# Slot for the second batch's context tile, and the pace of that batch's projections

A Trainium2 kernel in Tile, reviewed for correctness before it was run.

## The reference

~~~python
import numpy as np
import jax
import jax.numpy as jnp
def _softmax(x, axis=-1):
    return jax.nn.softmax(x, axis=axis)
def _gelu(x):
    return jax.nn.gelu(x, approximate=True)
def _silu(x):
    return jax.nn.silu(x)
def _sigmoid(x):
    return jax.nn.sigmoid(x)
def _layernorm(x, axis=-1, eps=1e-05):
    m = jnp.mean(x, axis=axis, keepdims=True)
    v = jnp.var(x, axis=axis, keepdims=True)
    return (x - m) / jnp.sqrt(v + eps)
def _scatter_add(tgt, idx, src, axis=0):
    return tgt.at[idx].add(src)
def _segment_sum(src, seg, n):
    return jax.ops.segment_sum(src, seg, n)
kernel_name = 'mk_flamingo_gated_d1_seqx_r4_439fe1'
def setup_inputs(seed: int=0):
    np.random.seed(seed)
    _w = jnp.asarray
    def _rec_inputs():
        import jax
        import jax.numpy as jnp
        _rk = jax.random.key(seed)
        x = -0.0002928 + 1 * jax.random.normal(jax.random.fold_in(_rk, 1), (8, 256, 512), jnp.float32)
        _lenS = 256 - jax.random.randint(jax.random.fold_in(_rk, 7), (8,), 0, max(1, 256 // 4) + 1, jnp.int32)
        _lenS2 = 256 - jax.random.randint(jax.random.fold_in(_rk, 8), (8,), 0, max(1, 256 // 4) + 1, jnp.int32)
        _ctx_2048P = jax.random.normal(jax.random.fold_in(_rk, 11), (8, 16, 512), jnp.float32)
        _ctx_2048c = jax.random.dirichlet(jax.random.fold_in(_rk, 511), 0.3 * jnp.ones((16,), jnp.float32), (8, 256))
        _ctx_2048t = jnp.einsum('bsk,bkd->bsd', _ctx_2048c, _ctx_2048P)
        _ctx_2048t = _ctx_2048t * jax.lax.rsqrt(jnp.mean(jnp.square(_ctx_2048t)) + 1e-12) * 0.953939
        ctx_2048 = -1.39393e-06 + 0.999914 * (_ctx_2048t + 0.3 * jax.random.normal(jax.random.fold_in(_rk, 611), (8, 256, 512), jnp.float32))
        _g = jax.random.normal(jax.random.fold_in(_rk, 9001), (2, 1), jnp.float32)
        _g = jnp.sign(_g) * jnp.maximum(jnp.abs(_g), 1.0) + (_g == 0) * 1.0
        g_xattn = _g[0]
        g_ffn = _g[1]
        return (x, ctx_2048, g_xattn, g_ffn)
    x, ctx_2048, g_xattn, g_ffn = _rec_inputs()
    def _L0_xattn_setup():
        import jax, jax.numpy as jnp
        import numpy as np
        HID = 512
        H = 32
        HK = 8
        G = H // HK
        D = HID // H
        T = 256
        W_ATT = 64
        W_SSM = 64
        def _heads(x, n):
            B, Tt, _ = x.shape
            return x.reshape(B, Tt, n, D).transpose(0, 2, 1, 3)
        def _attend(q, k, v):
            pos = jnp.arange(T)
            rel = pos[None, :] - pos[:, None]
            slopes = jnp.power(2.0, -8.0 * jnp.arange(H, dtype=jnp.float32) / H)
            alibi = slopes[:, None, None] * rel.astype(jnp.float32)
            bias = jnp.concatenate([alibi, alibi], axis=-1)
            delta = -rel
            ssm_mask = (delta >= 0) & (delta < W_SSM)
            att_mask = (delta >= 0) & (delta < W_ATT)
            mask = jnp.concatenate([ssm_mask, att_mask], axis=-1)
            scores = jnp.einsum('bhqd,bhkd->bhqk', q, k) / np.sqrt(D).astype(np.float32)
            scores = scores + bias[None]
            scores = jnp.where(mask[None, None], scores, -jnp.inf)
            wei = jax.nn.softmax(scores, axis=-1)
            return jnp.einsum('bhqk,bhkd->bhqd', wei, v)
        key = jax.random.key(seed)
        ks = jax.random.split(key, 8)
        s = lambda fan_in: 1.0 / np.sqrt(fan_in)
        return {'hidden_states': jax.random.normal(ks[0], (2, T, HID), jnp.float32), 'ssm_states': jax.random.normal(ks[1], (2, T, HID), jnp.float32), 'Wq': jax.random.normal(ks[2], (2 * HID, HID), jnp.float32) * s(2 * HID), 'Wk': jax.random.normal(ks[3], (HID, HK * D), jnp.float32) * s(HID), 'Wv': jax.random.normal(ks[4], (HID, HK * D), jnp.float32) * s(HID), 'Wsk': jax.random.normal(ks[5], (HID, HK * D), jnp.float32) * s(HID), 'Wsv': jax.random.normal(ks[6], (HID, HK * D), jnp.float32) * s(HID), 'Wo': jax.random.normal(ks[7], (HID, HID), jnp.float32) * s(HID)}
    _L0_xattn_all = _L0_xattn_setup()
    _L0_xattn_in = {k: v for k, v in _L0_xattn_all.items() if k in ('Wq', 'Wk', 'Wv', 'Wsk', 'Wsv', 'Wo')}
    del _L0_xattn_all
    def _L0_ffn_setup():
        import jax, jax.numpy as jnp
        import numpy as np
        H = 512
        I = 256
        K = 8
        E = 128
        TOPK = 4
        EPS = 1e-08
        key = jax.random.key(seed)
        ks = jax.random.split(key, 10)
        s = 0.02
        return {'x': jax.random.normal(ks[0], (4, 512, H), jnp.float32), 'w_router': jax.random.normal(ks[1], (H, E), jnp.float32) * s, 'w_gate': jax.random.normal(ks[2], (H, K * I), jnp.float32) * s, 'w_up': jax.random.normal(ks[3], (H, K * I), jnp.float32) * s, 'w_down': jax.random.normal(ks[4], (I, H), jnp.float32) * s, 'amplitudes': jax.random.normal(ks[5], (E, K, 2), jnp.float32) * 0.1, 'expert_scale': jnp.ones((E,), jnp.float32), 'shared_w_gate': jax.random.normal(ks[6], (H, 2 * I), jnp.float32) * s, 'shared_w_up': jax.random.normal(ks[7], (H, 2 * I), jnp.float32) * s, 'shared_w_down': jax.random.normal(ks[8], (2 * I, H), jnp.float32) * s}
    _L0_ffn_all = _L0_ffn_setup()
    _L0_ffn_in = {k: v for k, v in _L0_ffn_all.items() if k in ('w_router', 'w_gate', 'w_up', 'w_down', 'amplitudes', 'expert_scale', 'shared_w_gate', 'shared_w_up', 'shared_w_down')}
    del _L0_ffn_all
    return {'x': x, 'ctx_2048': ctx_2048, 'g_xattn': g_xattn, 'g_ffn': g_ffn, 'L0_xattn_Wq': _L0_xattn_in['Wq'], 'L0_xattn_Wk': _L0_xattn_in['Wk'], 'L0_xattn_Wv': _L0_xattn_in['Wv'], 'L0_xattn_Wsk': _L0_xattn_in['Wsk'], 'L0_xattn_Wsv': _L0_xattn_in['Wsv'], 'L0_xattn_Wo': _L0_xattn_in['Wo'], 'L0_ffn_w_router': _L0_ffn_in['w_router'], 'L0_ffn_w_gate': _L0_ffn_in['w_gate'], 'L0_ffn_w_up': _L0_ffn_in['w_up'], 'L0_ffn_w_down': _L0_ffn_in['w_down'], 'L0_ffn_amplitudes': _L0_ffn_in['amplitudes'], 'L0_ffn_expert_scale': _L0_ffn_in['expert_scale'], 'L0_ffn_shared_w_gate': _L0_ffn_in['shared_w_gate'], 'L0_ffn_shared_w_up': _L0_ffn_in['shared_w_up'], 'L0_ffn_shared_w_down': _L0_ffn_in['shared_w_down']}
def reference(x, ctx_2048, g_xattn, g_ffn, L0_xattn_Wq, L0_xattn_Wk, L0_xattn_Wv, L0_xattn_Wsk, L0_xattn_Wsv, L0_xattn_Wo, L0_ffn_w_router, L0_ffn_w_gate, L0_ffn_w_up, L0_ffn_w_down, L0_ffn_amplitudes, L0_ffn_expert_scale, L0_ffn_shared_w_gate, L0_ffn_shared_w_up, L0_ffn_shared_w_down):
    import jax
    import jax.numpy as jnp
    def _L0_xattn_ref(hidden_states, ssm_states, Wq, Wk, Wv, Wsk, Wsv, Wo):
        import jax, jax.numpy as jnp
        import numpy as np
        HID = 512
        H = 32
        HK = 8
        G = H // HK
        D = HID // H
        T = 256
        W_ATT = 64
        W_SSM = 64
        def _heads(x, n):
            B, Tt, _ = x.shape
            return x.reshape(B, Tt, n, D).transpose(0, 2, 1, 3)
        def _attend(q, k, v):
            pos = jnp.arange(T)
            rel = pos[None, :] - pos[:, None]
            slopes = jnp.power(2.0, -8.0 * jnp.arange(H, dtype=jnp.float32) / H)
            alibi = slopes[:, None, None] * rel.astype(jnp.float32)
            bias = jnp.concatenate([alibi, alibi], axis=-1)
            delta = -rel
            ssm_mask = (delta >= 0) & (delta < W_SSM)
            att_mask = (delta >= 0) & (delta < W_ATT)
            mask = jnp.concatenate([ssm_mask, att_mask], axis=-1)
            scores = jnp.einsum('bhqd,bhkd->bhqk', q, k) / np.sqrt(D).astype(np.float32)
            scores = scores + bias[None]
            scores = jnp.where(mask[None, None], scores, -jnp.inf)
            wei = jax.nn.softmax(scores, axis=-1)
            return jnp.einsum('bhqk,bhkd->bhqd', wei, v)
        B = hidden_states.shape[0]
        q = _heads(jnp.concatenate([ssm_states, hidden_states], axis=-1) @ Wq, H)
        k = _heads(hidden_states @ Wk, HK)
        v = _heads(hidden_states @ Wv, HK)
        ssm_k = _heads(ssm_states @ Wsk, HK)
        ssm_v = _heads(ssm_states @ Wsv, HK)
        rep = lambda x: jnp.repeat(x, G, axis=1)
        kcat = jnp.concatenate([rep(ssm_k), rep(k)], axis=2)
        vcat = jnp.concatenate([rep(ssm_v), rep(v)], axis=2)
        o = _attend(q, kcat, vcat)
        o = o.transpose(0, 2, 1, 3).reshape(B, T, HID)
        return o @ Wo
    def _L0_ffn_ref(x, w_router, w_gate, w_up, w_down, amplitudes, expert_scale, shared_w_gate, shared_w_up, shared_w_down):
        import jax, jax.numpy as jnp
        import numpy as np
        H = 512
        I = 256
        K = 8
        E = 128
        TOPK = 4
        EPS = 1e-08
        B, S, _ = x.shape
        T = B * S
        xt = x.reshape(T, H)
        probs = jax.nn.softmax(xt @ w_router, axis=-1)
        topk_p, topk_idx = jax.lax.top_k(probs, TOPK)
        topk_w = topk_p / (jnp.sum(topk_p, axis=-1, keepdims=True) + EPS)
        gate = (xt @ w_gate).reshape(T, K, I)
        up = (xt @ w_up).reshape(T, K, I)
        basis = jax.nn.silu(gate) * up
        p = amplitudes[..., 0] ** 2 + amplitudes[..., 1] ** 2
        mix = p / (jnp.sum(p, axis=-1, keepdims=True) + EPS)
        mix_sel = mix[topk_idx]
        mixed = jnp.einsum('tek,tki->tei', mix_sel, basis)
        down = jnp.einsum('tei,ih->teh', mixed, w_down)
        coeff = topk_w * expert_scale[topk_idx]
        out = jnp.einsum('teh,te->th', down, coeff)
        shared = jax.nn.silu(xt @ shared_w_gate) * (xt @ shared_w_up) @ shared_w_down
        out = out + shared
        return out.reshape(B, S, H)
    x = x + jnp.tanh(g_xattn[0]) * _L0_xattn_ref(_layernorm(x, axis=-1), ctx_2048, L0_xattn_Wq, L0_xattn_Wk, L0_xattn_Wv, L0_xattn_Wsk, L0_xattn_Wsv, L0_xattn_Wo)
    x = x + jnp.tanh(g_ffn[0]) * _L0_ffn_ref(_layernorm(x, axis=-1), L0_ffn_w_router, L0_ffn_w_gate, L0_ffn_w_up, L0_ffn_w_down, L0_ffn_amplitudes, L0_ffn_expert_scale, L0_ffn_shared_w_gate, L0_ffn_shared_w_up, L0_ffn_shared_w_down)
    return x
_drawn_inputs = setup_inputs
def setup_inputs(seed=0):
    import zlib
    import numpy as np
    out = dict(_drawn_inputs(seed))
    spreads = {'L0_ffn_expert_scale': (1.0, 0.6)}
    factors = {'L0_ffn_w_router': 8.0,
     'L0_ffn_w_gate': 4.714,
     'L0_ffn_w_up': 4.611,
     'L0_ffn_w_down': 4.605,
     'L0_ffn_amplitudes': 8.0,
     'L0_ffn_shared_w_gate': 2.822,
     'L0_ffn_shared_w_up': 2.763,
     'L0_ffn_shared_w_down': 2.768}
    for name, (base, spread) in spreads.items():
        noise = np.random.default_rng([zlib.crc32(name.encode()), seed]).standard_normal(out[name].shape)
        drawn = base * np.exp(spread * noise) if base else spread * noise
        out[name] = jnp.asarray(drawn.astype(out[name].dtype))
    for name, factor in factors.items():
        out[name] = (out[name] * factor).astype(out[name].dtype)
    return out
~~~

## The kernel before

This version passed the check below.

~~~python
from contextlib import ExitStack
from math import prod
import concourse.bass as bass
import concourse.tile as tile
from concourse import mybir
from concourse._compat import with_exitstack
from concourse.masks import make_identity
F32 = mybir.dt.float32
I32 = mybir.dt.int32
AF = mybir.ActivationFunctionType
ALU = mybir.AluOpType
AX = mybir.AxisListType
P = 128
B, T, HID = 8, 256, 512
NT = T // P
NC = HID // P
H, HK, D = 32, 8, 16
G = H // HK
NPAIR = HK // 2
Q = 32
NB = T // Q
NW = 3
WIN = 64
COLS = 2 * NW * Q
NK, I = 8, 256
E, TOPK = 128, 4
SI = 512
NSI = SI // P
LN_EPS, EPS = 1e-5, 1e-8
MASKED = 1e32
@with_exitstack
def gated_block(
    ctx: ExitStack,
    tc: tile.TileContext,
    x: bass.AP,
    context_t: bass.AP,
    g_xattn: bass.AP,
    g_ffn: bass.AP,
    wq: bass.AP,
    wk: bass.AP,
    wv: bass.AP,
    wsk: bass.AP,
    wsv: bass.AP,
    wo: bass.AP,
    w_router: bass.AP,
    w_gate: bass.AP,
    w_up: bass.AP,
    w_down: bass.AP,
    amplitudes: bass.AP,
    expert_scale: bass.AP,
    sw_gate: bass.AP,
    sw_up: bass.AP,
    sw_down: bass.AP,
    out: bass.AP,
):
    nc = tc.nc
    const = ctx.enter_context(tc.tile_pool(name="const", bufs=1))
    one = ctx.enter_context(tc.tile_pool(name="one", bufs=1))
    two = ctx.enter_context(tc.tile_pool(name="two", bufs=2))
    three = ctx.enter_context(tc.tile_pool(name="three", bufs=3))
    four = ctx.enter_context(tc.tile_pool(name="four", bufs=4))
    small = ctx.enter_context(tc.tile_pool(name="small", bufs=4))
    PS = bass.MemoryType.PSUM
    ps_sc = ctx.enter_context(tc.tile_pool(name="ps_sc", bufs=4, space=PS))
    ps_one = ctx.enter_context(tc.tile_pool(name="ps_one", bufs=1, space=PS))
    ps_gu = ctx.enter_context(tc.tile_pool(name="ps_gu", bufs=1, space=PS))
    sums = ctx.enter_context(
        tc.tile_pool(name="sums", bufs=1, space=bass.MemoryType.DRAM)
    )
    turns = [0]
    def next_bank(name):
        turns[0] += 1
        return ps_gu.tile([P, 2, T], F32, tag=f"gu{turns[0] % 3}", name=name)
    queue = []
    given = [-1.0]
    now = [0.0]
    GAP = 0.007
    def hold():
        me = object()
        queue.append(me)
        while queue[0] is not me or now[0] < given[0] + GAP:
            yield 0.4
    def give():
        queue.pop(0)
        given[0] = now[0]
    loaded = {}
    def load(b):
        xt = three.tile([P, NT, HID], F32, tag="x", name=f"x_{b}")
        nc.sync.dma_start(xt, x[b].rearrange("(t p) d -> p t d", p=P))
        return xt
    def load_context(b):
        ctT = one.tile([P, NC, T], F32, tag="sT" if b == 1 else "ctT", name=f"ctT_{b}")
        nc.sync.dma_start(ctT, context_t[b].rearrange("(c p) t -> p c t", p=P))
        return ctT
    def weight(src, rows, cols, name, eng):
        t = const.tile([P, rows // P, cols], F32, tag=name, name=name)
        eng.dma_start(t, src.rearrange("(c p) n -> p c n", p=P))
        return t
    x_0 = three.tile([P, NT, HID], F32, tag="x", name="x_0")
    ctT_0 = load_context(0)
    wsk_sb = weight(wsk, HID, HK * D, "wsk", nc.scalar)
    for t in range(NT):
        nc.sync.dma_start(x_0[:, t, :], x[0, t * P : (t + 1) * P, :])
    loaded[0] = x_0, ctT_0
    wq_sb = const.tile([P, 2 * NC, HID], F32, tag="wq", name="wq")
    for half, eng in enumerate((nc.scalar, nc.sync)):
        if half:
            wk_sb = weight(wk, HID, HK * D, "wk", nc.scalar)
        eng.dma_start(
            wq_sb[:, half * NC : (half + 1) * NC, :],
            wq[half * HID : (half + 1) * HID].rearrange("(c p) n -> p c n", p=P),
        )
    wsv_sb = weight(wsv, HID, HK * D, "wsv", nc.scalar)
    wv_sb = weight(wv, HID, HK * D, "wv", nc.sync)
    loaded[1] = load(1), load_context(1)
    ident = const.tile([P, P], F32, tag="ident", name="ident")
    make_identity(nc, ident)
    neghalf = const.tile([P, NT], F32, tag="neghalf", name="neghalf")
    nc.gpsimd.memset(neghalf, -0.5)
    def norm(xt, tiles, name):
        n = len(tiles)
        stats = small.tile([P, NT, 6], F32, tag="stats", name=f"st_{name}")
        mv = small.tile([P, NT, 2], F32, tag="mv", name=f"mv_{name}")
        for j, t in enumerate(tiles):
            nc.vector.bn_stats(stats[:, j, :], xt[:, t, :])
            nc.vector.bn_aggr(mv[:, j, :], stats[:, j, :])
        veps = small.tile([P, NT], F32, tag="veps", name=f"ve_{name}")
        nc.vector.tensor_scalar(veps[:, :n], mv[:, :n, 1], LN_EPS, None, op0=ALU.add)
        rstd = small.tile([P, NT], F32, tag="rstd", name=f"rs_{name}")
        nc.gpsimd.tensor_tensor(rstd[:, :n], veps[:, :n], neghalf[:, :n], ALU.pow)
        def normed():
            xns = []
            for j, t in enumerate(tiles):
                xn = two.tile([P, HID], F32, tag="xn", name=f"xn_{name}_{t}")
                nc.vector.tensor_scalar(
                    xn, xt[:, t, :], mv[:, j, 0:1], rstd[:, j : j + 1],
                    op0=ALU.subtract, op1=ALU.mult,
                )
                xns.append(xn)
            return xns
        return normed
    def transposed(dst, src, t, name, bank):
        pt = bank([P, NC, P], f"tr_{name}_{t}")
        for c in range(NC):
            nc.tensor.transpose(pt[:, c, :], src[:, c * P : (c + 1) * P], ident)
        return lambda: nc.scalar.copy(dst[:, :, t * P : (t + 1) * P], pt)
    first_normed = [norm(loaded[0][0], [t], f"a0_{t}")()[0] for t in range(NT)]
    rows_i = const.tile([P, 1], I32, tag="rows_i", name="rows_i")
    nc.gpsimd.iota(rows_i, pattern=[[0, 1]], base=0, channel_multiplier=1)
    odd_i = const.tile([P, 1], I32, tag="odd_i", name="odd_i")
    nc.vector.tensor_scalar(
        odd_i, rows_i, D, D.bit_length() - 1, op0=ALU.bitwise_and, op1=ALU.logical_shift_right
    )
    kmask = const.tile([P, 2], F32, tag="kmask", name="kmask")
    nc.vector.tensor_copy(kmask[:, 1:2], odd_i)
    nc.vector.tensor_scalar(
        kmask[:, 0:1], kmask[:, 1:2], -1.0, 1.0, op0=ALU.mult, op1=ALU.add
    )
    dist = three.tile([P, NPAIR, COLS], F32, tag="pr", name="dist")[:, 0, : NW * Q]
    slope = const.tile([P, 1], F32, tag="slope", name="slope")
    for g in range(G):
        d = dist[g * Q : (g + 1) * Q, :]
        nc.gpsimd.iota(
            d, pattern=[[-1, NW * Q]], base=WIN, channel_multiplier=1,
            allow_small_or_imprecise_dtypes=True,
        )
        nc.gpsimd.affine_select(
            out=d, in_=d, compare_op=ALU.is_ge, fill=MASKED, base=WIN,
            pattern=[[-1, NW * Q]], channel_multiplier=1,
        )
        nc.gpsimd.affine_select(
            out=d, in_=d, compare_op=ALU.is_ge, fill=MASKED, base=-1,
            pattern=[[1, NW * Q]], channel_multiplier=-1,
        )
        nc.gpsimd.memset(slope[g * Q : (g + 1) * Q, :], 2.0 ** (-8.0 * g / H))
    nbias = const.tile([P, HK, NW * Q], F32, tag="nbias", name="nbias")
    for kv in range(HK):
        nc.gpsimd.tensor_scalar(
            nbias[:, kv], dist, slope, 2.0 ** (-8.0 * G * kv / H), op0=ALU.mult, op1=ALU.mult
        )
    vpad = const.tile([P, NT * 2, (2 * HK + 1) * D], F32, tag="vpad", name="vpad")
    nc.gpsimd.memset(vpad.rearrange("p a n -> p (a n)"), 0.0)
    vbd = const.tile([P, P // Q, NT * 2, HK, 2 * D], F32, tag="vbd", name="vbd")
    gates = const.tile([P, 2], F32, tag="gates", name="gates")
    tg = const.tile([P, 2], F32, tag="tg", name="tg")
    wo_sb = const.tile([P, 2, 2, HID], F32, tag="wo", name="wo")
    mix = const.tile([E, NK], F32, tag="mix", name="mix")
    later = {}
    def other_weights():
        nc.sync.dma_start(gates[:, 0:1], g_xattn.partition_broadcast(P))
        nc.sync.dma_start(gates[:, 1:2], g_ffn.partition_broadcast(P))
        wo_v = wo.rearrange("(c kg r) n -> c r kg n", c=4, kg=4)
        for c in range(4):
            nc.sync.dma_start(
                wo_sb[c * 32 : (c + 1) * 32].rearrange("r kh gp n -> r (kh gp) n"), wo_v[c]
            )
        amp = const.tile([E, NK, 2], F32, tag="amp", name="amp")
        nc.sync.dma_start(amp, amplitudes)
        escale = const.tile([E, 1], F32, tag="escale", name="escale")
        nc.sync.dma_start(escale, expert_scale.rearrange("(e o) -> e o", o=1))
        later["wr"] = weight(w_router, HID, E, "wr", nc.sync)
        return amp, escale
    def feed_forward_weights():
        for i in range(2):
            for g in range(1, 5):
                load_gu(i, g)
        later["wd"] = weight(w_down, I, HID, "wd", nc.sync)
        later["sd"] = weight(sw_down[SI // 2 :], SI // 2, HID, "sd", nc.sync)
    def coefficients(amp, escale):
        nc.scalar.activation(tg, gates, AF.Tanh)
        psq = const.tile([E, NK, 2], F32, tag="psq", name="psq")
        nc.gpsimd.tensor_tensor(psq, amp, amp, ALU.mult)
        nc.gpsimd.tensor_tensor(mix, psq[:, :, 0], psq[:, :, 1], ALU.add)
        msum = const.tile([E, 1], F32, tag="msum", name="msum")
        nc.vector.tensor_reduce(msum, mix, AX.X, ALU.add)
        nc.vector.tensor_scalar(msum, msum, EPS, None, op0=ALU.add)
        mrec = const.tile([E, 1], F32, tag="mrec", name="mrec")
        nc.vector.reciprocal(mrec, msum)
        nc.vector.tensor_scalar(mix, mix, mrec, escale, op0=ALU.mult, op1=ALU.mult)
        nc.vector.tensor_scalar(mix, mix, 0.5, None, op0=ALU.mult)
    wgu = {}
    PIECES = NK + 2
    HALF = HID // 2
    scratch = {
        (k, g): sums.tile([P, 2, I], F32, tag=f"s{k}_{g}", name=f"s{k}_{g}")
        for k in range(NK)
        for g in range(1, 5)
    }
    def load_gu(i, g):
        b, k = divmod(i, PIECES)
        if b >= B or (k >= NK and g > 2):
            return
        wgu[i, g] = ts = [
            two.tile([P, 2, I], F32, tag=f"w{g}{j}", name=f"w{g}{j}_{i}")
            for j in range(1 if g == 3 else 2)
        ]
        if k >= NK:
            for half in range(2):
                nc.sync.dma_start(ts[half], (sw_gate if g == 1 else sw_up)[k - NK, half])
            return
        if g != 3 or b == 0:
            nc.sync.dma_start(ts[0], (w_gate, w_gate, w_up, w_up)[g - 1][k, int(g in (2, 4))])
        if b > 0:
            nc.sync.dma_start(ts[-1], scratch[k, g])
    def load_down(b, ic):
        wgu[b, "sd", ic] = t = two.tile([P, 2, I], F32, tag="w30", name=f"sd_{b}_{ic}")
        nc.sync.dma_start(t.rearrange("p c n -> p (c n)"), sw_down[ic * P : (ic + 1) * P, :])
    def after(i, g):
        b, k = divmod(i, PIECES)
        if g < 3:
            load_gu(i + 2, g)
        elif k < NK - 2:
            load_gu(i + 2, g)
        elif g == 3:
            load_down(b, k - (NK - 2))
        else:
            load_gu((b + 1) * PIECES + k - NK + 2, g)
    AFTER, BEFORE = 1.8, 0.8
    projected = {}
    ready = set()
    def project_first():
        xt, ctT = loaded[0]
        xnT = two.tile([P, NC, T], F32, tag="xo", name="xnT_0")
        kT = two.tile([P, 2, 2, T], F32, tag="kT", name="kT_0")
        qT = two.tile([P, NB, G, Q], F32, tag="qT", name="qT_0")
        tiles = [slice(t * P, (t + 1) * P) for t in range(NT)]
        def early(name, parts):
            bank = ps_sc.tile([P, 512], F32, tag="sc", name=name)
            return bank.rearrange("p (a n) -> p a n", a=parts)
        def keys(pk, s, cols):
            w_sb, src = ((wsk_sb, ctT), (wk_sb, xnT))[s]
            for c in range(NC):
                nc.tensor.matmul(
                    pk[:, s, cols], lhsT=w_sb[:, c, :], rhs=src[:, c, cols],
                    start=(c == 0), stop=(c == NC - 1),
                )
        def put_keys(pk, s, cols):
            for par in range(2):
                nc.scalar.activation(
                    kT[:, par, s, cols], pk[:, s, cols], AF.Copy, scale=kmask[:, par : par + 1]
                )
        def queries(pq, g, cols, cs):
            for c in cs:
                nc.tensor.matmul(
                    pq, lhsT=wq_sb[:, c, g * P : (g + 1) * P],
                    rhs=(ctT if c < NC else xnT)[:, c % NC, cols],
                    start=(c == 0), stop=(c == 2 * NC - 1),
                )
        def put_queries(pq, g, t):
            blocks = slice(t * NB // NT, (t + 1) * NB // NT)
            nc.scalar.activation(
                qT[:, blocks, g, :], pq.rearrange("p (b q) -> p b q", q=Q), AF.Copy, scale=-0.25
            )
        pk = early("pk_0", 2)
        keys(pk, 0, slice(0, T))
        pqs = [next_bank(f"pq_0_{g}")[:, 0, :P] for g in range(G - 1)]
        pqs.append(ps_one.tile([P, P], F32, tag="one", name="pq_0_3"))
        for g in range(G):
            queries(pqs[g], g, tiles[0], range(NC))
        put_keys(pk, 0, slice(0, T))
        transposed(xnT, first_normed[0], 0, "x0", lambda shape, name: early(name, NC))()
        keys(pk, 1, tiles[0])
        for g in range(G):
            queries(pqs[g], g, tiles[0], range(NC, 2 * NC))
        put_keys(pk, 1, tiles[0])
        for g in range(G):
            put_queries(pqs[g], g, 0)
        projected[0] = kT, qT
        yield 0.0
        evict = transposed(
            xnT, first_normed[1], 1, "x0",
            lambda shape, name: next_bank(name).rearrange("p t (a n) -> p (t a) n", n=P),
        )
        yield 0.5
        evict()
        pk = next_bank("pk_0_1")
        keys(pk, 1, tiles[1])
        yield 0.6
        put_keys(pk, 1, tiles[1])
        pv = next_bank("pv_0").rearrange("p t (s n) -> p t s n", s=2)
        for t in range(NT):
            for s, (w_sb, src) in enumerate(((wsv_sb, ctT), (wv_sb, xnT))):
                for c in range(NC):
                    nc.tensor.matmul(
                        pv[:, t, s, :], lhsT=src[:, c, tiles[t]], rhs=w_sb[:, c, :],
                        start=(c == 0), stop=(c == NC - 1),
                    )
            yield 1.0
        put_values(pv)
        ready.add("values")
        for g in range(G):
            pq = next_bank(f"pq_0_{g}_1")[:, 0, :P]
            queries(pq, g, tiles[1], range(2 * NC))
            yield 1.0
            put_queries(pq, g, 1)
    def put_values(pv):
        nc.scalar.copy(
            vpad[:, :, D:].rearrange("p a (k r) -> p a k r", r=2 * D)[:, :, :, :D],
            pv.rearrange("p t s (k d) -> p (t s) k d", d=D),
        )
    def project(b):
        def own():
            yield from hold()
        def bank(shape, name):
            return ps_one.tile(shape, F32, tag="one", name=name)
        free = give
        if b > 1:
            while b > 2 and b - 3 not in stored:
                yield 0.5
            loaded[b] = load(b), load_context(b)
            yield 16.0
        xt, ctT = loaded[b]
        normed = norm(xt, range(NT), f"a{b}")
        yield 3.0
        xns = normed()
        yield 3.0
        xnT = two.tile([P, NC, T], F32, tag="xo", name=f"xnT_{b}")
        for t in range(NT):
            yield from own()
            evict = transposed(xnT, xns[t], t, f"x{b}", bank)
            yield AFTER
            evict()
            free()
            yield BEFORE
        kT = two.tile([P, 2, 2, T], F32, tag="kT", name=f"kT_{b}")
        yield from own()
        pk = bank([P, 2, T], f"pk_{b}")
        for s, (w_sb, src) in enumerate(((wsk_sb, ctT), (wk_sb, xnT))):
            for c in range(NC):
                nc.tensor.matmul(
                    pk[:, s, :], lhsT=w_sb[:, c, :], rhs=src[:, c, :],
                    start=(c == 0), stop=(c == NC - 1),
                )
            yield AFTER
        for par in range(2):
            for s in range(2):
                nc.scalar.activation(
                    kT[:, par, s, :], pk[:, s, :], AF.Copy, scale=kmask[:, par : par + 1],
                )
        free()
        yield BEFORE
        qT = two.tile([P, NB, G, Q], F32, tag="qT", name=f"qT_{b}")
        for g in range(G):
            yield from own()
            pq = bank([P, T], f"pq_{b}_{g}")
            for c in range(2 * NC):
                nc.tensor.matmul(
                    pq, lhsT=wq_sb[:, c, g * P : (g + 1) * P],
                    rhs=(ctT if c < NC else xnT)[:, c % NC, :],
                    start=(c == 0), stop=(c == 2 * NC - 1),
                )
                if c % NC == NC - 1:
                    yield AFTER
            nc.scalar.activation(
                qT[:, :, g, :], pq.rearrange("p (b q) -> p b q", q=Q), AF.Copy, scale=-0.25
            )
            free()
            yield BEFORE
        projected[b] = kT, qT
        yield from own()
        pv = bank([P, NT, 2, HK * D], f"pv_{b}")
        for t in range(NT):
            for s, (w_sb, src) in enumerate(((wsv_sb, ctT), (wv_sb, xnT))):
                for c in range(NC):
                    nc.tensor.matmul(
                        pv[:, t, s, :], lhsT=src[:, c, t * P : (t + 1) * P], rhs=w_sb[:, c, :],
                        start=(c == 0), stop=(c == NC - 1),
                    )
            yield AFTER
        put_values(pv)
        free()
        yield BEFORE
    def attention(b):
        while b not in projected:
            yield 0.2
        kT, qT = projected.pop(b)
        oT = two.tile([P, 2, 2, T], F32, tag="xo", name=f"oT_{b}")
        groups = [
            (par, qb)
            for t in range(NT)
            for par in range(2)
            for qb in range(t * NB // NT, (t + 1) * NB // NT, 2)
        ]
        def seen(row, qb):
            return row.rearrange("p (s k) -> p s k", s=2)[:, :, max(0, NW - 1 - qb) * Q :]
        def score(i):
            par, qb0 = groups[i]
            scs = [
                ps_sc.tile([P, 2 * COLS + P], F32, tag="sc", name=f"sc_{b}_{i}_{p}")
                for p in range(NPAIR)
            ]
            for j in range(2):
                qb = qb0 + j
                first = max(0, qb - NW + 1)
                for p in range(NPAIR):
                    rows = slice(32 * p, 32 * (p + 1))
                    nc.tensor.matmul(
                        seen(scs[p][:, j * COLS : (j + 1) * COLS], qb),
                        lhsT=qT[rows, qb].rearrange("p g q -> p (g q)"),
                        rhs=kT[rows, par, :, first * Q : (qb + 1) * Q],
                        start=True, stop=True,
                    )
            return scs
        def soften(i, j, p, scs, pr, nmax, den):
            par, qb0 = groups[i]
            part = seen(pr[:, p, :], qb0 + j)
            n = part.shape[2]
            bias = nbias[:, 2 * p + par, NW * Q - n :]
            nc.vector.tensor_tensor_reduce(
                out=part, in0=seen(scs[p][:, j * COLS : (j + 1) * COLS], qb0 + j),
                in1=bass.AP(
                    tensor=bias.tensor, offset=bias.offset,
                    ap=[list(bias.ap[0]), [0, 2], [1, n]],
                ),
                scale=1.0, scalar=3.0e38, op0=ALU.add, op1=ALU.min,
                accum_out=nmax[:, p : p + 1],
            )
            exps.append((part, nmax[:, p : p + 1], den[:, p : p + 1]))
        def exponentials():
            for part, nmax, den in exps:
                nc.scalar.activation(
                    part, part, AF.Exp, bias=nmax, scale=-1.0, accum_out=den
                )
            exps.clear()
        exps = []
        def divide(i, j, pr, den):
            rden = small.tile([P, NPAIR], F32, tag="rden", name=f"rd_{b}_{i}_{j}")
            nc.vector.reciprocal(rden, den)
            for p in range(NPAIR):
                part = seen(pr[:, p, :], groups[i][1] + j)
                nc.gpsimd.tensor_scalar(
                    part, part, rden[:, p : p + 1], 1.0, op0=ALU.mult, op1=ALU.mult
                )
        def turn(u, pr, pt):
            qb = groups[u // 2][1] + u % 2
            lo = max(0, NW - 1 - qb) * Q
            nc.vector.transpose(
                pt[:, u % 4].rearrange("p c (s k) -> p (c s) k", s=2)[:, :, lo:],
                pr.rearrange("p c (s k) -> p (c s) k", s=2)[:, :, lo:],
            )
        def values(m, s, pt, scs):
            par, qb0 = groups[2 * m]
            kbs = range(max(0, qb0 - NW + 1), qb0 + P // Q)
            for kb in kbs:
                lo, hi = max(kb, qb0) - qb0, min(kb + NW - qb0, P // Q)
                for c in range(NPAIR):
                    for gp in range(2):
                        rows = slice(64 * gp, 64 * (gp + 1))
                        col = (s * NW + NW - 1 - qb0 - lo + kb) * Q
                        at = pt[rows, lo, c, col : col + Q]
                        moving = bass.AP(
                            tensor=at.tensor, offset=at.offset,
                            ap=[list(at.ap[0]), [NPAIR * COLS - Q, hi - lo], [1, Q]],
                        )
                        nc.tensor.matmul(
                            scs[gp][
                                32 * c : 32 * (c + 1), 2 * COLS + lo * Q : 2 * COLS + hi * Q
                            ],
                            lhsT=vbd[
                                rows, kb % (P // Q), kb // (P // Q) * 2 + s, 2 * c + par, :
                            ],
                            rhs=moving,
                            start=(kb == kbs[0] and s == 0),
                            stop=(kb == kbs[-1] and s == 1),
                            skip_group_check=True,
                        )
        def take(m, scs):
            par, qb0 = groups[2 * m]
            for gp in range(2):
                nc.scalar.copy(
                    oT[:, gp, par, qb0 * Q : qb0 * Q + P], scs[gp][:, 2 * COLS :]
                )
        n = len(groups)
        prs, dens, pts = {}, {}, {}
        for u in range(2 * n + 4):
            i, j = divmod(u, 2)
            if u == (1 if b > 0 else 3):
                while "values" not in ready:
                    yield 0.2
                for qd in range(P // Q):
                    for g in range(G):
                        at = D * (1 - g % 2)
                        nc.sync.dma_start(
                            vbd[g * Q : (g + 1) * Q, qd].rearrange("p a k r -> p a (k r)"),
                            vpad[qd * Q : (qd + 1) * Q, :, at : at + 2 * HK * D],
                        )
            m = i // 2 - 1 if i >= 3 and i % 2 else None
            if j == 0:
                if i < n:
                    scs = score(i)
                elif m is not None:
                    scs = [
                        ps_sc.tile([P, 2 * COLS + P], F32, tag="sc", name=f"sc_{b}_{i}_{p}")
                        for p in range(2)
                    ]
            if m is not None:
                values(m, j, pts[m], scs)
            exponentials()
            if i < n:
                prs[u] = three.tile([P, NPAIR, COLS], F32, tag="pr", name=f"pr_{b}_{u}")
                nmax = small.tile([P, NPAIR], F32, tag="nmax", name=f"nm_{b}_{u}")
                dens[u] = small.tile([P, NPAIR], F32, tag="den", name=f"dn_{b}_{u}")
            yield 1.0
            for step, ps in enumerate(((0,), (1,), (2, 3))):
                exponentials()
                for p in ps:
                    if i < n:
                        soften(i, j, p, scs, prs[u], nmax, dens[u])
                if step == (0 if b > 0 else 1) and 0 <= u - 1 < 2 * n:
                    divide((u - 1) // 2, (u - 1) % 2, prs[u - 1], dens.pop(u - 1))
                if step == (1 if b > 0 else 2) and 0 <= u - 2 < 2 * n:
                    k = (u - 2) // 4
                    if (u - 2) % 4 == 0:
                        pts[k] = two.tile(
                            [P, P // Q, NPAIR, COLS], F32, tag="pt", name=f"pt_{b}_{k}"
                        )
                    turn(u - 2, prs.pop(u - 2), pts[k])
                if step == 1 and j == 1 and m is not None:
                    take(m, scs)
                    if m == n // 4 - 1:
                        start(tail(b, 0, oT), 0.30 if b > 0 else 0.22, total=37.0)
                if u < 2 * n + 2:
                    yield 1.0 if i < n else 0.8
        start(tail(b, 1, oT), 0.31 if b > 0 else 0.16, total=37.0)
        yield 0.1
    hTs, coef, turned = {}, {}, set()
    sides = {}
    def token_sums(b, hT):
        sT = one.tile([P, NC, T], F32, tag="sT", name=f"sT_{b}").rearrange(
            "p s (c n) -> p s c n", n=P
        )
        a11, a12 = hT[:, : NC // 2, :P], hT[:, NC // 2 :, :P]
        a21, a22 = hT[:, : NC // 2, P:], hT[:, NC // 2 :, P:]
        nc.vector.tensor_add(sT[:, 0], a21, a22)
        nc.vector.tensor_sub(sT[:, 1], sT[:, 0], a11)
        nc.vector.tensor_sub(sT[:, 2], a11, a21)
        nc.vector.tensor_sub(sT[:, 3], a12, sT[:, 1])
        return sT
    def tail(b, t, oT):
        mine = []
        def take_bank():
            mine.append("fed" in ready)
            if mine[-1]:
                yield from hold()
        def give_bank():
            if mine[-1]:
                give()
        def bank(shape, name):
            if mine[-1]:
                return ps_one.tile(shape, F32, tag="one", name=name)
            flat = next_bank(name).rearrange("p a n -> p (a n)")[:, : prod(shape[1:])]
            return flat.rearrange("p (a n) -> p a n", a=shape[1]) if len(shape) == 3 else flat
        n = f"{b}_{t}"
        xt, _ = loaded[b]
        yield 2.0
        while t > 0 and (b, t - 1) not in turned:
            yield 0.4
        yield from take_bank()
        po = bank([P, HID], f"po_{n}")
        for ch in range(4):
            nc.tensor.matmul(
                po, lhsT=oT[:, ch // 2, ch % 2, t * P : (t + 1) * P],
                rhs=wo_sb[:, ch % 2, ch // 2, :], start=(ch == 0), stop=(ch == 3),
            )
        yield 4.5
        nc.vector.scalar_tensor_tensor(
            out=xt[:, t, :], in0=po, scalar=tg[:, 0:1], in1=xt[:, t, :],
            op0=ALU.mult, op1=ALU.add,
        )
        give_bank()
        normed = norm(xt, [t], f"f{b}")
        yield 2.5
        (xn,) = normed()
        yield 3.0
        if t == 0:
            hTs[b] = two.tile([P, NC, T], F32, tag="hT", name=f"hT_{b}")
        hT = hTs[b]
        yield from take_bank()
        evict = transposed(hT, xn, t, f"f{b}", bank)
        yield 2.5
        evict()
        give_bank()
        yield 2.5
        turned.add((b, t))
        if t == NT - 1:
            sides[b] = token_sums(b, hT)
        yield from take_bank()
        pl = bank([P, E], f"pl_{n}")
        for c in range(NC):
            nc.tensor.matmul(
                pl, lhsT=hT[:, c, t * P : (t + 1) * P], rhs=later["wr"][:, c, :],
                start=(c == 0), stop=(c == NC - 1),
            )
        yield 3.5
        nmax = small.tile([P, 1], F32, tag="rnm", name=f"rnm_{n}")
        nc.vector.tensor_reduce(nmax, pl, AX.X, ALU.max, negate=True)
        prob = one.tile([P, E + 4], F32, tag="prob", name=f"prob_{n}")
        nc.gpsimd.memset(prob[:, E:], -1.0)
        den = small.tile([P, 1], F32, tag="rdn", name=f"rdn_{n}")
        nc.scalar.activation(prob[:, :E], pl, AF.Exp, bias=nmax, scale=1.0, accum_out=den)
        give_bank()
        yield 2.5
        rden = small.tile([P, 1], F32, tag="rrd", name=f"rrd_{n}")
        nc.vector.reciprocal(rden, den)
        nc.vector.tensor_scalar(prob[:, :E], prob[:, :E], rden, None, op0=ALU.mult)
        top = small.tile([P, 8], F32, tag="top", name=f"top_{n}")
        nc.vector.max(out=top, in_=prob[:, :E])
        tsum = small.tile([P, 1], F32, tag="tsum", name=f"tsum_{n}")
        nc.vector.tensor_reduce(tsum, top[:, :TOPK], AX.X, ALU.add)
        nc.vector.memset(top[:, TOPK:], -1.0)
        rest = one.tile([P, E + 4], F32, tag="rest", name=f"rest_{n}")
        nc.vector.match_replace(out=rest, in_to_replace=top, in_values=prob, imm_value=0.0)
        sel = rest[:, :E]
        nc.vector.tensor_sub(sel, prob[:, :E], sel)
        nc.vector.tensor_scalar(tsum, tsum, EPS, None, op0=ALU.add)
        rts = small.tile([P, 1], F32, tag="rts", name=f"rts_{n}")
        nc.vector.reciprocal(rts, tsum)
        yield 4.0
        yield from take_bank()
        pst = bank([P, P], f"pst_{n}")
        nc.tensor.transpose(pst, sel, ident)
        yield 2.5
        selT = one.tile([P, P], F32, tag="selT", name=f"selT_{n}")
        nc.scalar.copy(selT, pst)
        give_bank()
        yield 1.5
        yield from take_bank()
        pc = bank([P, NK], f"pc_{n}")
        nc.tensor.matmul(pc, lhsT=selT, rhs=mix, start=True, stop=True)
        yield 2.5
        cf = small.tile([P, NK], F32, tag="cf", name=f"cf_{n}")
        nc.vector.tensor_scalar(cf, pc, rts, None, op0=ALU.mult)
        give_bank()
        coef[b, t] = cf
        yield 0.0
    def sub(k, which):
        (b11, t1), (b21, t2), (b12,), (b22, t4) = (wgu[k, g] for g in range(1, 5))
        if which == 1:
            nc.vector.tensor_sub(t1, b12, b11)
        elif which == 3:
            nc.vector.tensor_sub(b12, b22, b12)
        else:
            nc.gpsimd.tensor_sub(t2, b22, t1)
            nc.gpsimd.tensor_sub(t4, b21, t2)
    def keep(k, *groups):
        for g in groups:
            nc.sync.dma_start(scratch[k, g], wgu[k, g][-1])
    stored = set()
    def tanh(gate, name):
        th = four.tile([P, I], F32, tag="th", name=name)
        nc.scalar.activation(th, gate, AF.Tanh, scale=0.5)
        return th
    def silu2(th, gate):
        nc.vector.scalar_tensor_tensor(
            out=th, in0=th, scalar=1.0, in1=gate, op0=ALU.add, op1=ALU.mult
        )
    def feed_forward(b):
        while b > 0 and b - 1 not in stored:
            yield 0.2
        while b not in sides:
            yield 0.2
        ready.add("fed")
        hT = hTs[b]
        xt, _ = loaded[b]
        mixed = [one.tile([P, I], F32, tag=f"mixed{t}", name=f"mixed_{b}_{t}") for t in range(NT)]
        ths = {}
        sT = sides.pop(b)
        lower, upper = range(NC // 2), range(NC // 2, NC)
        sides_of = {
            1: [hT[:, c, :P] for c in lower],
            2: [hT[:, c, :P] for c in upper],
            3: [sT[:, 3, c, :] for c in lower],
            4: [hT[:, c, P:] for c in upper],
            5: [sT[:, 0, c, :] for c in lower],
            6: [sT[:, 1, c, :] for c in lower],
            7: [sT[:, 2, c, :] for c in lower],
        }
        weights_of = {1: (1, 0), 5: (1, 1), 2: (2, 0), 6: (2, 1), 7: (3, 0), 3: (4, 0), 4: (4, 1)}
        def block(k, m, dst, first=False):
            g, j = weights_of[m]
            w = wgu[b * PIECES + k, g][j]
            for c in range(NC // 2):
                nc.tensor.matmul(
                    dst, lhsT=sides_of[m][c], rhs=w[:, c, :],
                    start=(first and c == 0), stop=(c == NC // 2 - 1), skip_group_check=True,
                )
        odd, even, tiles = {}, {}, {}
        def tmp(pool, tag, k):
            t = tiles[tag, k] = pool.tile([P, I], F32, tag=tag, name=f"{tag}_{b}_{k}")
            return t
        def one_and_five(k):
            odd[k] = next_bank(f"m15_{b}_{k}")
            block(k, 1, odd[k][:, 0, :], first=True)
            block(k, 5, odd[k][:, 1, :])
            after(b * PIECES + k, 1)
        def keep_one_and_five(k):
            nc.scalar.copy(tmp(two, "u", k), odd[k][:, 0, :])
            nc.scalar.copy(tmp(two, "m5", k), odd[k][:, 1, :])
        def seven_and_six(k):
            even[k] = next_bank(f"m76_{b}_{k}")
            block(k, 7, even[k][:, 0, :], first=True)
            block(k, 6, even[k][:, 1, :])
            after(b * PIECES + k, 3)
        def keep_seven(k):
            u, m7 = tiles["u", k], tmp(two, "m7", k)
            nc.scalar.copy(m7, even[k][:, 0, :])
            yield 0.6
            nc.vector.tensor_add(u, u, even[k][:, 1, :])
            nc.gpsimd.tensor_add(m7, m7, u)
            nc.gpsimd.tensor_add(m7, m7, tiles.pop(("m5", k)))
        def two_and_three(k):
            block(k, 2, odd[k][:, 0, :])
            block(k, 3, odd[k][:, 1, :])
            after(b * PIECES + k, 2)
        def first_tile(k):
            bank = odd.pop(k)
            nc.vector.tensor_add(tmp(one, "up0", k), tiles["u", k], bank[:, 1, :])
            th = tanh(bank[:, 0, :], f"th_{b}_0_{k}")
            yield 0.6
            silu2(th, bank[:, 0, :])
            ths[k, 0] = th
        def four(k):
            block(k, 4, even[k][:, 0, :])
            after(b * PIECES + k, 4)
        def second_gate(k):
            gate = tmp(one, "gate1", k)
            nc.vector.tensor_add(gate, tiles.pop(("u", k)), even.pop(k)[:, 0, :])
            yield 0.5
            th = tanh(gate, f"th_{b}_1_{k}")
            yield 0.6
            silu2(th, gate)
            ths[k, 1] = th
        def mix_product(k, t):
            th, up = ths.pop((k, t)), tiles.pop(("m7" if t else "up0", k))
            nc.vector.scalar_tensor_tensor(
                out=th if k else mixed[t], in0=th, scalar=coef[b, t][:, k : k + 1], in1=up,
                op0=ALU.mult, op1=ALU.mult,
            )
            if k:
                nc.gpsimd.tensor_add(mixed[t], mixed[t], th)
        first = b == 0
        if first:
            keep(0, 1)
        for k in range(NK):
            more = first and k + 1 < NK
            one_and_five(k)
            if first:
                keep(k, 3)
            if k:
                yield from first_tile(k - 1)
            yield 1.13 if k else 1.73
            if k:
                four(k - 1)
            keep_one_and_five(k)
            if k:
                mix_product(k - 1, 0)
                yield 0.86
            if first:
                keep(k, 2)
            seven_and_six(k)
            if k:
                yield from second_gate(k - 1)
            if more:
                sub(k + 1, 1)
            yield 0.63 if k else 1.73
            if first:
                keep(k, 4)
            two_and_three(k)
            if k:
                mix_product(k - 1, 1)
            yield from keep_seven(k)
            if more:
                sub(k + 1, 3)
                sub(k + 1, 2)
            yield 1.13
            if more:
                keep(k + 1, 1)
        i = b * PIECES + NK
        shT = one.tile([P, NSI, T], F32, tag="shT", name=f"shT_{b}")
        def act(ic, pg):
            th = tanh(pg[:, 0, :], f"sth_{b}_{ic}")
            yield 0.7
            silu2(th, pg[:, 0, :])
            nc.vector.scalar_tensor_tensor(
                out=shT[:, ic, :], in0=th, scalar=0.5, in1=pg[:, 1, :],
                op0=ALU.mult, op1=ALU.mult,
            )
        last = None
        for ic in range(NSI):
            pg = next_bank(f"ps_{b}_{ic}")
            for j in range(2):
                w = wgu[i + ic // 2, j + 1]
                for c in range(NC):
                    nc.tensor.matmul(
                        pg[:, j, :], lhsT=w[c // 2][:, c % 2, ic % 2 * P : (ic % 2 + 1) * P],
                        rhs=hT[:, c, :], start=(c == 0), stop=(c == NC - 1),
                    )
                if ic == 0:
                    if j == 0:
                        yield from first_tile(NK - 1)
                        yield 1.13
                        four(NK - 1)
                        mix_product(NK - 1, 0)
                        yield 0.86
                    else:
                        yield from second_gate(NK - 1)
                        yield 0.63
            if ic % 2:
                for g in range(1, 3):
                    after(i + ic // 2, g)
            cost = 3.46 if ic > 0 else 0.0
            if last is not None:
                yield from act(*last)
                cost -= 0.7
            last = ic, pg
            if ic == 1:
                mix_product(NK - 1, 1)
            yield cost
            if ic == 2:
                pm = next_bank(f"pm_{b}").rearrange("p t (j n) -> p t j n", j=2)
                for t in range(NT):
                    for j in range(2):
                        nc.tensor.transpose(
                            pm[:, t, j, :], mixed[t][:, j * P : (j + 1) * P], ident
                        )
        mT = one.tile([P, NT, 2, P], F32, tag="mT", name=f"mT_{b}")
        nc.scalar.copy(mT, pm)
        late = act(*last)
        down = [wgu[b, "sd", ic].rearrange("p c n -> p (c n)") for ic in range(NSI // 2)]
        down += [later["sd"][:, ic, :] for ic in range(NSI // 2)]
        pds = []
        for t in range(NT):
            po = next_bank(f"pd_{b}_{t}").rearrange("p a n -> p (a n)")
            pds.append(po)
            for ic in range(NSI // 2):
                nc.tensor.matmul(
                    po, lhsT=shT[:, ic, t * P : (t + 1) * P], rhs=down[ic],
                    start=(ic == 0), stop=False,
                )
        for k in range(2):
            load_gu((b + 1) * PIECES + k, 3)
        cost = 3.46
        for step in late:
            yield step
            cost -= step
        yield cost
        for t, po in enumerate(pds):
            inner = [(mT[:, t, j, :], later["wd"][:, j, :]) for j in range(2)]
            inner += [
                (shT[:, ic, t * P : (t + 1) * P], down[ic]) for ic in range(NSI // 2, NSI)
            ]
            for j, (lhsT, rhs) in enumerate(inner):
                nc.tensor.matmul(po, lhsT=lhsT, rhs=rhs, start=False, stop=(j == len(inner) - 1))
            yield 3.46
            nc.vector.scalar_tensor_tensor(
                out=xt[:, t, :], in0=po, scalar=tg[:, 1:2], in1=xt[:, t, :],
                op0=ALU.mult, op1=ALU.add,
            )
            nc.sync.dma_start(out[b, t * P : (t + 1) * P, :], xt[:, t, :])
        stored.add(b)
    EARLY, FIRST = -0.2, -0.04
    active = []
    def start(gen, length, at=None, total=8.0):
        active.append([now[0] if at is None else at, gen, length / total])
    def once(what, *args):
        what(*args)
        yield 0.0
    def run(until):
        while active:
            item = min(active, key=lambda a: a[0])
            if item[0] >= until:
                return
            now[0] = item[0]
            cost = next(item[1], None)
            if cost is None:
                active.remove(item)
            else:
                item[0] += cost * item[2]
    with tc.manual_schedule():
        first = project_first()
        next(first)
        coef_in = other_weights()
        start(attention(0), 0.42, at=-0.62, total=74.1)
        start(first, 0.12, at=-0.615, total=7.1)
        start(project(1), 0.48, at=-0.54, total=44.0)
        start(once(feed_forward_weights), 1.0, at=-0.52)
        start(once(coefficients, *coef_in), 1.0, at=-0.46)
        for k, which in enumerate((1, 3, 2)):
            start(once(sub, 0, which), 1.0, at=-0.32 + 0.03 * k)
        at = -0.2
        while 0 not in sides:
            at += 0.005
            run(at)
        for b in range(B):
            if b > 0:
                run(b + EARLY)
                if b + 1 < B:
                    start(attention(b + 1), 0.86, at=b + EARLY, total=74.1)
                run(float(b))
                at = float(b)
            else:
                start(attention(1), 0.74, at=max(at, FIRST), total=74.1)
            start(feed_forward(b), b + 1.0 - at, at=at, total=73.2)
            if b + 2 < B:
                start(project(b + 2), 0.62, at=b + 0.01, total=60.0)
        run(float(B + 1))
_INS = [
    "x", "ctx_2048", "g_xattn", "g_ffn",
    "L0_xattn_Wq", "L0_xattn_Wk", "L0_xattn_Wv", "L0_xattn_Wsk", "L0_xattn_Wsv", "L0_xattn_Wo",
    "L0_ffn_w_router", "L0_ffn_w_gate", "L0_ffn_w_up", "L0_ffn_w_down",
    "L0_ffn_amplitudes", "L0_ffn_expert_scale",
    "L0_ffn_shared_w_gate", "L0_ffn_shared_w_up", "L0_ffn_shared_w_down",
]
def kernel(**inputs):
    import numpy as np
    import concourse.bacc as bacc
    from concourse.bass_utils import run_bass_kernel_spmd
    nc = bacc.Bacc("TRN2", target_bir_lowering=False, num_devices=1)
    arrays, args = {}, []
    for name in _INS:
        a = np.asarray(inputs[name])
        if name == "L0_xattn_Wq":
            a = a.reshape(-1, HK, G, D).transpose(0, 2, 1, 3).reshape(a.shape)
        if name == "ctx_2048":
            a = a.transpose(0, 2, 1)
        if name.endswith(("w_gate", "w_up")):
            a = a.reshape(2, 2, P, -1, I).transpose(3, 0, 2, 1, 4)
        a = np.ascontiguousarray(a)
        arrays[f"in_{name}"] = a
        args.append(
            nc.dram_tensor(f"in_{name}", a.shape, mybir.dt.from_np(a.dtype), kind="ExternalInput").ap()
        )
    args.append(nc.dram_tensor("out_0", (B, T, HID), F32, kind="ExternalOutput").ap())
    with tile.TileContext(nc) as tc:
        gated_block(tc, *args)
    r = run_bass_kernel_spmd(nc, [arrays], core_ids=[0])
    return r.results[0]["out_0"]
~~~

## The change

The second batch's context, `ctT_1`, borrows an SBUF slot that is idle during the prologue, so that it can load before the pipeline starts. The change moves the loan from the token-sums tile `sT` to the shared-expert tile `shT`, which has the same shape and is first needed much later. With that deadline gone, `project(1)` is spread over 0.54 of a period instead of 0.48. Its matmuls and evictions then press less on the first batch's attention and tail.

~~~diff
--- before.py
+++ after.py
@@ -88,9 +88,9 @@
         xt = three.tile([P, NT, HID], F32, tag="x", name=f"x_{b}")
         nc.sync.dma_start(xt, x[b].rearrange("(t p) d -> p t d", p=P))
         return xt
     def load_context(b):
-        ctT = one.tile([P, NC, T], F32, tag="sT" if b == 1 else "ctT", name=f"ctT_{b}")
+        ctT = one.tile([P, NC, T], F32, tag="shT" if b == 1 else "ctT", name=f"ctT_{b}")
         nc.sync.dma_start(ctT, context_t[b].rearrange("(c p) t -> p c t", p=P))
         return ctT
     def weight(src, rows, cols, name, eng):
         t = const.tile([P, rows // P, cols], F32, tag=name, name=name)
@@ -921,9 +921,9 @@
         next(first)
         coef_in = other_weights()
         start(attention(0), 0.42, at=-0.62, total=74.1)
         start(first, 0.12, at=-0.615, total=7.1)
-        start(project(1), 0.48, at=-0.54, total=44.0)
+        start(project(1), 0.54, at=-0.54, total=44.0)
         start(once(feed_forward_weights), 1.0, at=-0.52)
         start(once(coefficients, *coef_in), 1.0, at=-0.46)
         for k, which in enumerate((1, 3, 2)):
             start(once(sub, 0, which), 1.0, at=-0.32 + 0.03 * k)
~~~

## The check

The check is the build for the chip, then a run in the instruction-level simulator with its race detector on. The run must end, and the outputs must be finite and agree with the reference within bounds. The ways it can end:

A. it passes
B. a data race: two accesses to the same memory (SBUF, PSUM or DRAM) that nothing orders, a PSUM bank conflict among them
C. a semaphore race: a wait that different increments can meet, or an increment or clear that is not ordered with a wait and can change what the wait sees
D. deadlock or hang: instructions wait on each other for ever, whether the build finds the cycle, the simulator stops, or the run times out
E. NaN or inf turns up in an output or on the way
F. wrong values: finite, but they differ from the reference by more than the check allows
G. a read of memory that was never written or still holds another tile's data, or an access out of bounds
H. the build refuses the kernel: no space, an operand or instruction that the hardware rules do not allow, or a check of the builder such as low-precision accumulation
I. the chip stops the program with an error

## The review, before the run

Program order comes from the Python clock in `run`, so the review recomputes that clock and checks each shared slot against it.

**New loan, tag `shT` (pool `one`, one slot).** `ctT_1` and `shT` are both [128, 4, 256] F32, so size and SBUF budget do not change. The last readers of `ctT_1` are the value matmuls of `project(1)`. The rate is 0.54/44 = 0.01227 per unit. The value group for t=1 comes at 35.0 units, which is -0.110. `shT_0` is first written in `act`, after all eight basis pieces. `feed_forward(0)` starts near -0.13 at 0.0154 per unit, and the pieces alone take about 47 units, so that write lies beyond 0.6. The old tile's readers all precede the new tile's writer, so there is no slot cycle.

**Old loan, tag `sT`.** `attention(0)` takes 72.8 units at 0.42/74.1 and ends near -0.207. `tail(0, 1)` reaches `token_sums` 17 units later at 0.16/37, near -0.134. The slower `project(1)` still reads `ctT_1` at -0.110, so the old tag would have broken. With the new tag, `sT_0` is the first tenant of its slot.

**Tag `xo` (two slots).** The order changes here. `oT_0` is first written by `take(0)` at 30 units, -0.450. `xnT_1` is first written by `evict()` at 7.8 units, which was -0.455 and is now -0.444. The sequence becomes `xnT_0`, `oT_0`, `xnT_1`. `xnT_1` must now take the slot of `xnT_0`, whose last reader is in `project_first`, finished near -0.495. The next tenants, `xnT_2` and `oT_1`, come near 0.256 and 0.260. By then `xnT_1` (last read -0.110) and `oT_0` (last read about -0.20) are free. Safe.

**`vpad` and `vbd`: the place that deserves the least trust.** `projected[b] = kT, qT` is set before `put_values(pv)`. `attention(1)` waits only for `projected` and the once-set `"values"` before its `vbd` DMAs at `u == 1`. Nothing but the clock keeps these DMAs from copying batch 0's values.
- `projected[1]` is set at 33.2 units, -0.133, and `put_values` is emitted at 36.8 units, -0.088.
- `attention(1)` starts at `max(at, FIRST)` = -0.04, and its DMAs follow four units later, near 0.0. The margin is about 0.09.
- Had `attention(1)` been waiting on `projected`, 3.6 × 0.01227 = 0.044 would have lost to 0.040. It is not waiting.
- `attention(0)` copies `vpad` near -0.552, well before it is overwritten.

**`ps_one` (one bank).** `project(1)` now overlaps the time after `ready.add("fed")`. `tail(0, 1)` took its logits bank at -0.134, before `fed`, through `next_bank`. Its next request, for `pst`, comes near -0.091 and goes through `hold`. `project(1)` gives the bank back at -0.088, and with `GAP` the tail proceeds near -0.080. `coef[0, 1]` is then set near -0.05. `mix_product(0, 1)` needs it at 9.51 units, about 0.017, so there is no KeyError.

**Other tiles.**
- `xn`: the second transpose of `xn_a1` comes at 8.6 units, -0.434. `tail(0, 0)` writes its `xn` near -0.306. Safe.
- `kT` and `qT`: batch 1 takes each tag's second slot. Safe.
- `gu0` to `gu2`: `project(1)` does not use them, and the start of `feed_forward(0)` is unchanged. Safe.
- `ctT`: `ctT_2` follows `ctT_0`, whose readers end in `project_first`. Safe.
- Weight loads, `scratch` and the `sub` steps keep their times. Safe.

**Hardware ordering.** Tile derives the waits from these accesses, and every wait and slot release found points to an instruction emitted earlier. No semaphore is written by hand. Arithmetic, shapes, accumulation flags and operand placement are untouched, so numerics and legality carry over from the version that passed.

Chances: A 94%, B 1%, C 0.5%, D 2%, E 0.3%, F 1.2%, G 0.5%, H 0.4%, I 0.1%.

Forecast: A.

## The result

The version passed the check. It also gave the right result on a Trainium2 chip.

## An earlier try

An earlier version of this change deadlocked:

~~~text
DeadlockException: Deadlock detected!
Tile sT_0_1303 (needed by I-1304, InstTensorTensor from kernel.py::574) is waiting for a slot of tag 'sT' of pool 'one' (bufs=1); all of that tag's slots are held by ctT_1_102.
Tile w30_2_1372 (needed by I-1373, InstDMACopy from kernel.py::242) is waiting for a slot of tag 'w30' of pool 'two' (bufs=2); all of that tag's slots are held by w30_0_494, w30_1_505.
If the tiles on a line above must be live at the same time, raise bufs= for their tag or give some of them another tag.
  line 974, in kernel: with tile.TileContext(nc) as tc:
~~~

From that version to this one:

~~~diff
--- before.py
+++ after.py
@@ -89,7 +89,7 @@
         nc.sync.dma_start(xt, x[b].rearrange("(t p) d -> p t d", p=P))
         return xt
     def load_context(b):
-        ctT = one.tile([P, NC, T], F32, tag="sT" if b == 1 else "ctT", name=f"ctT_{b}")
+        ctT = one.tile([P, NC, T], F32, tag="shT" if b == 1 else "ctT", name=f"ctT_{b}")
         nc.sync.dma_start(ctT, context_t[b].rearrange("(c p) t -> p c t", p=P))
         return ctT
     def weight(src, rows, cols, name, eng):
~~~

## Which parts matter

Each of these was run through the same check:

- the change without its part at lines 92 to 92 (from `ctT = one.tile([P, NC, T], F32, tag="sT" if b == 1 else "ctT", name=f"`) of the kernel before: deadlocked ("DeadlockException: Deadlock detected! / Tile sT_0_1303 (needed by I-1304, InstTensorTensor from kernel.py::574) is waiting for a slot of tag 'sT' of pool 'one' (bufs=1); all of that tag's slots are held by ctT_1_102. / Tile w30_2_1372 (needed by I-1373, InstDMACopy from kernel.py::242) is waiting for a slot of tag 'w30' of pool 'two' (bufs=2); all of that tag's slots are held by w30_0_494, w30_1_505.")
- the change without its part at lines 925 to 925 (from `start(project(1), 0.48, at=-0.54, total=44.0)`) of the kernel before: passed the check

## Why

**The loaned slot decides it.** `load_context` gives `ctT_1` the only slot of a tag in pool `one` (`bufs=1`). The next tile of that tag can take the slot only after the last read of `ctT_1`. Those last reads are the value matmuls in `project(1)` (`lhsT=src[:, c, t * P : (t + 1) * P]` with `src` = `ctT`).

At the pace `0.54/44`, the t=0 group is emitted at 33.2 units (about -0.1325) and the t=1 group at 35.0 units (about -0.110). With the tag `shT`, the next tenant is `shT_0`, first written in `act`. The eight pieces of `feed_forward(0)` come before it and take about 47.5 units from -0.13, which ends near 0.60. Every reader of `ctT_1` therefore precedes the waiter in code. Both tiles are [128, 4, 256] F32, so space does not change.

**The slip is the earlier try, with 0.54 and the tag `sT`.** `tail(0, 1)` reaches `token_sums` 17 units after about -0.207, near -0.134. In code order this gives:
1. `ctT_1`, the holder, loaded in the prologue.
2. `nc.vector.tensor_add(sT[:, 0], a21, a22)`, the waiter for `sT_0`.
3. The t=0 value matmuls, near -0.1325.
4. `feed_forward(0)`, started at -0.13, whose `one_and_five(0)` emits `block(k, 5, odd[k][:, 1, :])`, which reads `sT`.
5. The t=1 value matmuls, near -0.110, the last readers of `ctT_1`.

If TensorE keeps this order, item 5 stands behind item 4, item 4 needs `sT_0`, and `sT_0` waits for item 5. The tool says just this of the slot: "all of that tag's slots are held by ctT_1_102".

The `w30` line of the message fits as a consequence. By the name pattern `w{g}{j}_{i}`, `w30_2` is the load `load_gu(2, 3)`, called by `after(0, 3)` in `seven_and_six(0)`. Piece 0's slot is read by block 7, which also needs `sT`.

**The runs with a part left out.** Without the tag part the kernel deadlocked with the same message. Without the pace part, that is `shT` with 0.48, it passed. The pace creates the need and the tag meets it. At 0.48 the t=1 value matmuls fall near -0.158, ahead of `token_sums`, which is why the kernel before could use `sT`. By the same clock the t=1 value matmuls fall behind `token_sums` from a pace near 0.511, and behind the start of `feed_forward(0)` from a pace near 0.515 (neither was run).

**Tag `xo`.** The slower pace moves the first write of `xnT_1` from about -0.455 to -0.444, past the first write of `oT_0` at about -0.450. `xnT_1` then follows `xnT_0`, whose readers in `project_first` end near -0.512. The final run passes with this order.

**`vpad` and `vbd`.** `projected[b] = kT, qT` precedes `put_values(pv)`, and `"values"` is added to `ready` only once. `put_values` for batch 1 comes near -0.088. The copies of `attention(1)` come near 0.0, because it starts at `FIRST`. Had they come first, they would have copied batch 0's values, properly ordered and finite but wrong (not run).

**`ps_one`.** `project(1)` now holds its turn until about -0.088. `tail(0, 1)` asks for `pst` near -0.091 and waits in `hold`. `coef[0, 1]` is still set near -0.05, ahead of its use near 0.017.

**Not settled.** How strictly `tc.manual_schedule()` keeps each engine's order is not shown; the deadlock is consistent with strict order. The margins for `xo`, `vpad` and `ps_one` are clock arithmetic and no run isolates them. No run gives a duration, so any gain in speed is open.

## On a chip

Some faults are not reported by the chip, so that a comparison with the reference has to catch them: the page "PSUM — Partial Sum Buffer" of the Trainium skill states that misused accumulation flags give wrong numbers and no error, and `block` with `start=(first and c == 0)` relies on those flags in lines the change does not touch. The stated right result on a Trainium2 chip answers this for the inputs that were run. Whether the new pace is faster there rests on nothing shown.

## The review in hindsight

The forecast was right. The deciding step was to compute both clocks for one slot: "`token_sums` 17 units later at 0.16/37, near -0.134. The slower `project(1)` still reads `ctT_1` at -0.110, so the old tag would have broken." The earlier try and the run without the tag part, which by the printed diffs are the same code, both deadlocked on that slot, between `sT_0` and `ctT_1`.

The step has one gap. A reader emitted after the waiter makes a cycle only if something also holds that reader back. The review did not name it. The code shows a candidate: `feed_forward(0)` starts at -0.13, between the two value groups, and its `block(k, 5, odd[k][:, 1, :])` puts matmuls that need `sT` ahead of the t=1 value matmuls on TensorE.

The review also noticed that the slower pace swaps `oT_0` and `xnT_1` in tag `xo`, a side effect that the diff does not show. Its remark on `vpad` names a real dependence on the clock, which these runs neither broke nor tested.

## What to carry to other kernels

When a tile borrows a single slot from another tag, list the borrower's last readers and the next tenant's first writer in code order, and check that every reader comes first. When work that fills or reads such a tile is slowed down, do this again, since a pace change can move readers past writers without touching a tile line. If a reader does fall behind the waiter, look for an instruction ahead of that reader on its engine that needs the waiting tile, directly or through other work; if the engine keeps its order, that closes a cycle. Moving the loan to a tag first written much later cured it here.
